# A change to a kernel

A Trainium2 kernel in raw Bass. Each change is traced through the code before it is run; then its result is given, and at the end why.

## The kernel

This version passes the check below. Parts that the changes do not touch are left out, as marked.

~~~python
from contextlib import ExitStack
from dataclasses import dataclass
import numpy as np
import concourse.bass as bass
from concourse import mybir
F32 = mybir.dt.float32
BF16 = mybir.dt.bfloat16
I32 = mybir.dt.int32
ALU = mybir.AluOpType
ACT = mybir.ActivationFunctionType
AX = mybir.AxisListType
P = 128
B, S, D = 8, 256, 128
TPB = S // P
NT = B * TPB
H, HD = 16, 8
VW = HD + 1
BIG = -1.0e30
LEAST = -3.0e38
# ... lines 20 to 22 left out
        self.sem, self.n = sem, n
# ... lines 24 to 34 left out
    def step(self, ins):
        ins.then_inc(self.count.sem, 1)
        self.k += 1
        self.eng.wait_ge(self.count.sem, self.count.now(self.b, self.k))
# ... lines 39 to 54 left out
        def sb(name, shape, dt=F32):
            return ctx.enter_context(nc.sbuf_tensor(name, shape, dt))
        self.x = sb("x_resid", [P, NT, D])
        self.ctx = sb("ctx_nat", [P, NT, D])
        self.ctxT = sb("ctx_T", [P, NT * P])
        self.stats = sb("bn_stats", [P, TPB, 6])
        self.agg = sb("bn_aggr", [P, TPB, 2])
        self.mv = sb("mean_var", [P, NT, 2])
        self.rstd = sb("rstd", [P, NT])
        self.lnv = sb("ln_var", [P, NT])
        self.eps = sb("eps_col", [P, 1])
        self.ident = sb("ident", [P, P])
        self.identb = sb("identb", [P, P], BF16)
        self.ones_row = sb("ones_row", [1, S])
        self.bias = sb("bias_rows", [1, 4, P])
# ... lines 70 to 72 left out
def layernorm_scales(nc, mem, name, sem):
    with nc.Block() as block:
        @block.scalar
        def _(act):
            act.preload_act_table_set("natural_log_exp_and_others")
            nc.scalar.activation(mem.lnv[:], mem.mv[:, :, 1], ACT.Ln, bias=mem.eps[:]).then_inc(sem, 1)
            act.wait_ge(sem, 1)
            nc.scalar.activation(mem.rstd[:], mem.lnv[:], ACT.Exp, scale=-0.5).then_inc(sem, 1)
# ... lines 81 to 83 left out
    mean = mem.mv[:, bass.ds(b * TPB, TPB), 0:1].to_broadcast([P, TPB, D])
    rstd = mem.rstd[:, bass.ds(b * TPB, TPB)].unsqueeze(2).to_broadcast([P, TPB, D])
# ... lines 86 to 110 left out
        sems = ctx.enter_context(Semaphores(nc))
        def sb(name, shape, dt=F32):
            return ctx.enter_context(nc.sbuf_tensor(name, shape, dt))
        def sem(name):
            return sems(name)
# ... lines 116 to 134 left out
        lora_done, chain = sem("lora_done"), sem("prologue_chain")
# ... lines 136 to 183 left out
            def _(sp):
                for dst, src in firsts:
                    sp.dma_start(dst, src).then_inc(first, 16)
                for dst, src in loads:
                    sp.dma_start(dst, src).then_inc(loaded, 16)
                for dst, src in late:
                    sp.dma_start(dst, src).then_inc(w["late"], 16)
# ... lines 191 to 265 left out
            def _(act):
                for i, (src, dst) in enumerate(turns):
                    if i % 2 == 0:
                        act.wait_ge(turned, i + 1)
                        nc.scalar.copy(dst, psum[i % rings][0:src.shape[1], 0:src.shape[0]]).then_inc(moved_act, 1)
# ... lines 271 to 279 left out
                nc.vector.tensor_scalar(w["low4"][:], kind[:, 2, 0:1], 4.0, None, ALU.is_equal)
                for j in range(4):
                    nc.vector.tensor_scalar(w["rows4"][:, j:j + 1], kind[:, 0, 0:1], 8.0 * j, None, ALU.is_equal)
                    last = nc.vector.tensor_scalar(w["sel4"][:, j, :], slot[:, 1, :], float(j), None, ALU.is_equal)
# ... lines 284 to 326 left out
        def _(sp):
            for dst, src in loads:
                sp.dma_start(dst, src).then_inc(w["late"], 16)
    w["late_count"] += 16 * len(loads)
def multi_head(nc, mem, w, name, *, wq=None, wq_rot=None, wk=None, wk_rot=None, wv=None, wo, bq=None, bk=None, bv=None,
# ... lines 332 to 336 left out
    RING, LAG = 4, 3
    QUADS = H // 4
    rope = wq_rot is not None
    with ExitStack() as ctx:
        sems = ctx.enter_context(Semaphores(nc))
        def sb(n, shape, dt=F32):
            return ctx.enter_context(nc.sbuf_tensor(f"{name}_{n}", shape, dt))
        def ps(n):
            return ctx.enter_context(nc.psum_tensor(f"{name}_{n}", [P, 512], F32))
# ... lines 346 to 349 left out
        qT = sb("qT", [P, S]) if wq is not None else hT
# ... lines 351 to 353 left out
        mx = sb("mx", [P, TPB, H])
        nm = w["nm"]
        probs = sb("probs", [P, RING, 2 * S])
        rec, y, yT = sb("rec", [P, TPB, H, 1]), sb("y", [P, TPB, D]), sb("yT", [P, S])
        proj = sb("proj", [P, TPB, D]) if relu else None
        if dram_mask is not None:
            mrow, mcol = sb("mrow", [P, TPB, S]), sb("mcol", [P, TPB * S])
            msum, junk = sb("msum", [P, RING, 2 * S]), sb("junk", [P, TPB, S])
        if stick:
            z, soft = w["scores"][:, 0:H * WIDTH].rearrange("p (h n) -> p h n", h=H), sb("softplus", [P, H, WIDTH])
        psT, psQ, psK, psO = ps("psT"), ps("psQ"), ps("psK"), ps("psO")
        bank = [ps(f"bank{i}") for i in range(RING)]
        O = psO[:, 0:TPB * H * VW].rearrange("p (t h e) -> p t h e", t=TPB, h=H)
        pair = psT[:, 0:S], psT[:, S:2 * S]
        ahead = wq is not None and not rope
        turned_y = psQ[:, S:2 * S] if ahead else pair[1]
        result = psK[:, S:2 * S] if ahead else psK[:, 0:S]
        scales = sems(f"{name}_scales")
        ones_set = sems(f"{name}_v_ones")
        first_chain = sems(f"{name}_first_chain")
        s_h, s_hturned, s_hT, s_cT = count("h_ready"), count("h_turned"), count("hT_ready"), count("cT_ready")
        s_proj, s_q, s_k, s_v = count("projected"), count("q_ready"), count("k_ready", H), count("v_ready")
        s_score, s_max = count("scores_done", H), count("max_done", H)
        s_mturned, s_nm = count("max_turned"), count("neg_max_ready")
        s_logit, s_prob, s_pv = count("logits_done", H), count("probs_ready", H), count("pv_done", H)
        s_y, s_yturned, s_yT, s_out, s_x = (count("y_ready"), count("y_turned"), count("yT_ready"),
                                            count("out_done"), count("x_done"))
        s_mask, s_mt, s_mcol = count("mask_loaded", 16), count("mask_turned"), count("mask_column_ready")
        s_sum = count("masked_logits", H)
        s_z, s_min, s_act, s_ln = count("z_copied", H), count("z_clamped", QUADS), count("exp_done", QUADS), count("ln_done", QUADS)
        s_soft, s_cut = count("softplus_ready", QUADS), count("softplus_masked", QUADS)
        chain = count("dve_chain", 8 + 3 * rope + relu + (wq is not None and not rope))
# ... lines 386 to 389 left out
                def _(sp):
                    s_mask.credit(sp)
                    with sp.Fori(0, B) as b:
                        sp.wait_ge(s_max.sem, s_max.before(b, H))
                        sp.dma_start(mrow[:], dram_mask[bass.ds(b, 1), 0, :, :].rearrange("a (t p) k -> p (a t) k", p=P)
                                     ).then_inc(s_mask.sem, 16)
# ... lines 396 to 422 left out
                def project(dst, lhsT, rhs, bias):
                    last = nc.tensor.matmul(dst, lhsT, rhs, start=True, stop=bias is None)
                    if bias is not None:
                        last = nc.tensor.matmul(dst, bias[0], bias[1], start=False, stop=True)
                    return last
# ... lines 428 to 482 left out
                def turn(b):
                    pe.wait_ge(s_h.sem, s_h.now(b, 1))
                    mem.settle(pe)
                    for t in range(TPB):
                        last = nc.tensor.transpose(psT[:, t * P:(t + 1) * P], h[:, t, :], mem.ident[:])
                    last.then_inc(s_hturned.sem, 1)
# ... lines 489 to 580 left out
                def keep_h(b):
                    act.wait_ge(s_hturned.sem, s_hturned.now(b, 1))
                    nc.scalar.copy(hT[:], pair[0]).then_inc(s_hT.sem, 1)
# ... lines 584 to 655 left out
                        nc.vector.tensor_scalar(kTm[:, g, :], keys, w["rows"][:, g:g + 1], None, ALU.mult).then_inc(s_k.sem, 1)
# ... lines 657 to 739 left out
def quad_heads(nc, mem, w, name, *, wq, wk, wv, wo, wq_rot=None, wk_rot=None, bq=None, bk=None, bv=None, bo=None,
               cross=False, mask, scale):
    KINDS = ((0, 0), (1, 0), (1, 1))
    SLOTS, ITEMS, SLOT = 6, 12, 32
    RING = 3
    SCORE_AT = ((0, 0), (2, 0), (2, 1), (2, 2), (0, 1), (0, 2))
    rope = wq_rot is not None
    biased = bo is not None
    with ExitStack() as ctx:
        sems = ctx.enter_context(Semaphores(nc))
        def sb(n, shape, dt=F32):
            return ctx.enter_context(nc.sbuf_tensor(f"{name}_{n}", shape, dt))
        def ps(n):
            return ctx.enter_context(nc.psum_tensor(f"{name}_{n}", [P, 512], F32))
        def sem(n):
            return sems(f"{name}_{n}")
        h = sb("h", [P, TPB, D])
        hT = sb("hT", [P, 2, S])
        qT, kT = sb("qT", [P, 3, S]), sb("kT", [P, 3, S])
        qm, km = sb("qm", [P, 3, 4, S]), sb("km", [P, 3, 4, S])
        turned = sb("roped", [P, 4, S]) if rope else None
        v = sb("v", [P, 3, TPB * H * SLOT])
        mx, part = sb("mx", [P, TPB, 4, 32]), sb("mx_part", [P, 2, 4, 4])
        hi, nm = sb("max_hi", [P, S], BF16), sb("neg_max", [P, S], BF16)
        probs = sb("probs", [P, 2, 2, 3, 512])
        raw, yT = sb("raw", [P, 2, S]), sb("yT", [P, 2, S])
        wo_rows = sb("wo_rows", [P, 2, P])
        out_bias = sb("out_bias", [P, D]) if biased else None
        psS = [ps("psS0"), ps("psS1")]
        psL = [ps(f"psL{i}") for i in range(RING)]
        psO, psM, psN = ps("psO"), ps("psM"), ps("psN")
        O = psO[:].rearrange("p (a q) -> p a q", a=2)
        scales, consts = sem("scales"), sem("consts")
        s_rows, s_rows_kept, s_biased = sem("out_rows"), sem("out_rows_kept"), sem("x_biased")
        s_h, s_turn, s_hT = sem("h_ready"), sem("h_turned"), sem("hT_ready")
        s_q, s_qT, s_k, s_kT = sem("q_projected"), sem("qT_ready"), sem("k_projected"), sem("kT_ready")
        s_qm, s_km = sem("q_masked"), sem("k_masked")
        s_vp, s_v = sem("v_projected"), sem("v_ready")
        s_score, s_red = sem("scores_filled"), sem("scores_reduced")
        s_mx, s_mxt, s_nm = sem("max_ready"), sem("max_turned"), sem("neg_max_ready")
        s_logit, s_prob, s_pv = sem("logits_filled"), sem("probs_ready"), sem("pv_done")
        s_raw, s_den, s_ln, s_rec = sem("raw_ready"), sem("sums_spread"), sem("log_ready"), sem("reciprocal_ready")
        s_yT, s_out, s_x = sem("yT_ready"), sem("out_done"), sem("x_done")
        s_rq, s_rk = sem("q_roped"), sem("k_roped")
        chain = sem("dve_chain")
        layernorm_scales(nc, mem, name, scales)
        with nc.Block() as block:
# ... lines 787 to 796 left out
                        last = nc.gpsimd.tensor_scalar(dst[:, b % 3, j, :], src[:, b % 3, :], w["rows4"][:, j:j + 1], None, ALU.mult)
# ... lines 798 to 828 left out
                        last = nc.tensor.matmul(psN[:, (a + 1) * P:(a + 2) * P], w["place"][:, a, :], wo, start=True, stop=True)
                    last.then_inc(s_rows, 1)
                def turn(b):
                    pe.wait_ge(s_h, b + 1)
                    if b >= 1:
                        pe.wait_ge(s_v, b)
                    for t in range(TPB):
                        last = nc.tensor.transpose(psM[:, t * P:(t + 1) * P], h[:, t, :], mem.ident[:])
                    last.then_inc(s_turn, 1)
# ... lines 838 to 846 left out
                def keys(b):
                    pe.wait_ge(s_rq, b + 1)
                    nc.tensor.matmul(psM[:, 0:S], wk, hT[:, b % 2, :], start=True, stop=True)
                    nc.tensor.matmul(psM[:, S:2 * S], wk_rot, hT[:, b % 2, :], start=True, stop=True).then_inc(s_k, 1)
# ... lines 851 to 860 left out
                def free_score_banks(m):
                    if m >= 1:
                        pe.wait_ge(s_red, 2 * m)
                    if m % SLOTS == 0:
                        pe.wait_ge(s_km, m // SLOTS + 1)
# ... lines 866 to 943 left out
                def spread_sums(b):
                    pe.wait_ge(s_raw, b + 1)
                    pe.wait_ge(s_nm, min(b + 2, B))
                    if b >= 1:
                        pe.wait_ge(s_x, b)
                    nc.tensor.matmul(psN[:], w["spread"][:], raw[:], start=True, stop=True).then_inc(s_den, 1)
# ... lines 950 to 1027 left out
            def _(act):
# ... lines 1029 to 1033 left out
                def keep_h(b):
                    act.wait_ge(s_turn, b + 1)
                    if b >= 2:
                        act.wait_ge(s_vp, b - 1)
                    nc.scalar.copy(hT[:, b % 2, :], psM[:, 0:S]).then_inc(s_hT, 1)
# ... lines 1039 to 1050 left out
                def keep_raw(b):
                    act.wait_ge(s_pv, 4 * (b + 1))
                    if b >= 1:
                        act.wait_ge(s_yT, b)
                    nc.scalar.copy(raw[:], O).then_inc(s_raw, 1)
# ... lines 1056 to 1067 left out
                for b in range(B):
                    for n in range(SLOTS):
                        for a in range(2):
                            half, k = divmod(n, 3)
# ... lines 1072 to 1087 left out
            def _(dve):
# ... lines 1089 to 1091 left out
                def next_h(b):
                    if b >= 1:
                        dve.wait_ge(s_turn, b)
                    xb = mem.x[:, b * TPB:(b + 1) * TPB, :]
                    mean = mem.mv[:, b * TPB:(b + 1) * TPB, 0:1].to_broadcast([P, TPB, D])
                    rstd = mem.rstd[:, b * TPB:(b + 1) * TPB].unsqueeze(2).to_broadcast([P, TPB, D])
# ... lines 1098 to 1105 left out
                def rotate_keys(b):
# ... lines 1107 to 1109 left out
                    nc.vector.tensor_tensor(turned[:, 2:4, :], psM[:].rearrange("p (a s) -> p a s", a=2), w["rope"][:],
                                            ALU.mult).then_inc(s_rk, 1)
                def keep_v(b):
                    dve.wait_ge(s_vp, b + 1)
                    if b >= 3:
                        dve.wait_ge(s_pv, 4 * (b - 2))
                    nc.vector.tensor_copy(v[:, b % 3, :].rearrange("p (g e) -> p g e", e=SLOT)[:, :, 0:HD],
                                          psM[:, 0:S].rearrange("p (g e) -> p g e", e=HD)).then_inc(s_v, 1)
                def reduce(m):
                    b, p = divmod(m, SLOTS)
                    r0, k = SCORE_AT[p]
                    for a in range(2):
                        r = r0 + a
                        dve.wait_ge(s_score, 2 * m + a + 1)
                        if k == 0:
                            if b >= 1:
                                dve.wait_ge(s_mxt, b)
# ... lines 1127 to 1129 left out
                        nc.vector.tensor_reduce(dst, psS[a][:].rearrange("p (j n) -> p j n", j=4), AX.X, ALU.max).then_inc(s_red, 1)
                def gather_max(b):
                    dve.wait_ge(s_red, ITEMS * (b + 1))
                    steps.step(nc.vector.tensor_tensor(mx[:, 1, :, 0:4], part[:, 0, :, :], part[:, 1, :, :], ALU.max))
                    nc.vector.tensor_copy(mx[:, :, :, 4:8], mx[:, :, :, 0:4]).then_inc(s_mx, 1)
                def negate(b):
                    dve.wait_ge(s_mxt, b + 1)
                    steps.step(nc.vector.tensor_scalar(hi[:], psN[:, 0:S], -1.0, None, ALU.mult))
                    steps.step(nc.vector.tensor_scalar(hi[:], hi[:], w["low4"][:, 0:1], None, ALU.mult))
                    if b >= 1:
                        dve.wait_ge(s_logit, ITEMS * b)
                    nc.vector.scalar_tensor_tensor(nm[:], psN[:, 0:S], -1.0, hi[:], ALU.mult, ALU.subtract).then_inc(s_nm, 1)
                def divide(b):
                    dve.wait_ge(s_rec, b + 1)
                    nc.vector.tensor_tensor(yT[:], yT[:], raw[:], ALU.mult).then_inc(s_yT, 1)
                def settle_x(b):
                    if biased:
                        dve.wait_ge(s_biased, b + 1)
                    dve.wait_ge(s_out, b + 1)
                    xb = mem.x[:, b * TPB:(b + 1) * TPB, :]
                    nc.vector.tensor_tensor(xb, xb, psN[:, 0:S].rearrange("p (t d) -> p t d", t=TPB), ALU.add).then_inc(s_x, 1)
                    dve.wait_ge(s_x, b + 1)
# ... lines 1152 to 1167 left out
                gather_max(0)
                reduce(SLOTS)
                negate(0)
                for b in range(B):
                    for n in range(SLOTS):
                        m = SLOTS * (b + 1) + n + 1
                        if n == 5 and b + 1 < B:
                            gather_max(b + 1)
                        if m < SLOTS * B:
                            reduce(m)
                        if n == 0 and b + 2 < B and rope:
                            rotate(b + 2)
                        if n == 1 and b + 2 < B and rope:
                            rotate_keys(b + 2)
                        if n == 2 and b + 2 < B:
                            keep_v(b + 2)
                        if n == 3 and b > 0:
                            divide(b - 1)
                        if n == 4 and b > 0:
                            settle_x(b - 1)
                        if n == 5:
                            if b + 1 < B:
                                negate(b + 1)
                            if b + 4 < B:
# ... lines 1192 to 1197 stand in the diff
    SC = float(D) ** -0.5
    with ExitStack() as ctx:
        sems = ctx.enter_context(Semaphores(nc))
        def sb(n, shape, dt=F32):
            return ctx.enter_context(nc.sbuf_tensor(f"{name}_{n}", shape, dt))
        def ps(n):
            return ctx.enter_context(nc.psum_tensor(f"{name}_{n}", [P, 512], F32))
        def count(n, k=1):
            return Count(sems(f"{name}_{n}"), k)
        h, hT = sb("h", [P, TPB, D]), sb("hT", [P, S])
        cT = None if dilated else sb("cT", [P, S])
        qT, kT = (sb("qT", [P, S]), sb("kT", [P, S])) if causal else (hT, hT if dilated else cT)
        v = h if dilated else sb("v", [P, TPB, D])
        if gnosis:
            gT, sig, mixed = sb("gT", [GN, 2, S]), sb("tanh", [P, TPB, S]), sb("mixed", [P, TPB, S])
            y, yT = sb("y", [P, TPB, D]), sb("yT", [P, S])
        mx, neg, total, rec = sb("mx", [P, TPB, 1]), sb("neg", [P, TPB]), sb("total", [P, TPB]), sb("rec", [P, TPB])
        e, eT = sb("e", [P, TPB, S]), sb("eT", [P, TPB, S])
        psT, psQ, psV, psS, psG, psE, psO, psY = (ps(n) for n in ("psT", "psQ", "psV", "psS", "psG", "psE", "psO", "psY"))
        scales = sems(f"{name}_scales")
        first_chain = sems(f"{name}_first_chain")
        s_h, s_hturned, s_hT, s_cT, s_vc = (count(n) for n in ("h_ready", "h_turned", "hT_ready", "cT_ready", "v_copied"))
        s_proj, s_kv, s_q = count("projected"), count("v_ready"), count("qk_ready")
        s_score, s_tanh, s_neg, s_exp = count("scores_done"), count("tanh_ready"), count("neg_ready"), count("exp_ready")
        s_eturned, s_eT, s_pv = count("e_turned"), count("eT_ready"), count("pv_done")
        s_y, s_yturned, s_yT, s_out, s_x = (count(n) for n in ("y_ready", "y_turned", "yT_ready", "out_done", "x_done"))
        chain = count("dve_chain", 8 + 2 * gnosis + dilated)
        layernorm_scales(nc, mem, name, scales)
        with nc.Block() as block:
            @block.gpsimd
            def _(pool):
                if not dilated:
                    s_cT.credit(pool)
                    with pool.Fori(0, B) as b:
                        pool.wait_ge(s_score.sem, s_score.before(b, 1))
                        pool.wait_ge(s_proj.sem, s_proj.before(b, 1))
                        mem.settle(pool)
                        nc.gpsimd.tensor_copy(cT[:], mem.ctxT[:, bass.ds(b * S, S)]).then_inc(s_cT.sem, 1)
            @block.tensor
            def _(pe):
                for c in (s_hturned, s_proj, s_score, s_eturned, s_pv, s_yturned, s_out):
                    c.credit(pe)
                def turn(b):
                    pe.wait_ge(s_h.sem, s_h.now(b, 1))
                    pe.wait_ge(s_hT.sem, s_hT.before(b, 1))
# ... lines 1243 to 1246 left out
                def projections(b):
                    pe.wait_ge(s_hT.sem, s_hT.now(b, 1))
# ... lines 1249 to 1263 left out
                def batch(b, final):
                    if dilated:
                        pe.wait_ge(s_hT.sem, s_hT.now(b, 1))
# ... lines 1267 to 1271 left out
                    for t in range(TPB):
                        at = psS[:, t * S:t * S + KEYS[t]]
                        last = nc.tensor.matmul(at, qT[:, t * P:(t + 1) * P], kT[:, 0:KEYS[t]], start=True, stop=gnosis,
                                                skip_group_check=True)
# ... lines 1276 to 1341 left out
                def keep_h(b):
                    act.wait_ge(s_hturned.sem, s_hturned.now(b, 1))
                    act.wait_ge(s_score.sem, s_score.before(b, 1))
                    nc.scalar.copy(hT[:], psT[:, 0:S]).then_inc(s_hT.sem, 1)
# ... lines 1346 to 1444 left out
def normalize_and_turn(nc, mem, w, name, hT, h_all=None, router=None):
    with ExitStack() as ctx:
        sems = ctx.enter_context(Semaphores(nc))
        def sb(n, shape, dt=F32):
            return ctx.enter_context(nc.sbuf_tensor(f"{name}_{n}", shape, dt))
# ... lines 1450 to 1452 left out
        psT = ctx.enter_context(nc.psum_tensor(f"{name}_psT", [P, 512], F32))
# ... lines 1454 to 1521 left out
def turn_scaled(nc, mem, w, name, h_all, score, hsT):
    with ExitStack() as ctx:
# ... lines 1524 to 1527 left out
        psT = ctx.enter_context(nc.psum_tensor(f"{name}_psX", [P, 512], F32))
# ... lines 1529 to 1531 left out
            def _(dve):
                s_hs.credit(dve)
                with dve.Fori(0, B) as b:
                    dve.wait_ge(s_turned.sem, s_turned.before(b, 1))
                    nc.vector.tensor_tensor(hs[:], tile2(h_all, b), score[:, bass.ds(b * TPB, TPB)].unsqueeze(2).to_broadcast([P, TPB, D]),
                                            ALU.mult).then_inc(s_hs.sem, 1)
# ... lines 1538 to 1548 left out
            def _(act):
                s_kept.credit(act)
                with act.Fori(0, B) as b:
                    act.wait_ge(s_turned.sem, s_turned.now(b, 1))
                    mem.settle(act)
                    nc.scalar.copy(hsT[:, bass.ds(b * S, S)], psT[:, 0:S]).then_inc(s_kept.sem, 1)
def experts(nc, mem, w, name, members, func, gates=None, stats=True):
# ... lines 1556 to 1561 left out
    with ExitStack() as ctx:
        sems = ctx.enter_context(Semaphores(nc))
        def sb(n, shape, dt=F32):
            return ctx.enter_context(nc.sbuf_tensor(f"{name}_{n}", shape, dt))
        def ps(n):
            return [ctx.enter_context(nc.psum_tensor(f"{name}_{n}{i}", [P, 512], F32)) for i in range(2)]
# ... lines 1568 to 1664 left out
def route_expert_choice(nc, mem, w, name, logits, gates, E, keep):
    with ExitStack() as ctx:
        sems = ctx.enter_context(Semaphores(nc))
        def sb(n, shape, dt=F32):
            return ctx.enter_context(nc.sbuf_tensor(f"{name}_{n}", shape, dt))
        def sem(n):
            return sems(f"{name}_{n}")
        R = B * E
# ... lines 1673 to 1706 left out
            def _(act):
                act.wait_ge(chain, 2)
                nc.scalar.activation(ex[:], ex[:], ACT.Exp).then_inc(e_done, 1)
# ... lines 1710 to 1727 left out
def route_top2(nc, mem, w, name, logits, gates, E, capacity):
    with ExitStack() as ctx:
        sems = ctx.enter_context(Semaphores(nc))
        def sb(n, shape, dt=F32):
            return ctx.enter_context(nc.sbuf_tensor(f"{name}_{n}", shape, dt))
        def sem(n):
            return sems(f"{name}_{n}")
        wide = [P, NT, E]
        probs, rest, equal, count = sb("probs", wide), sb("rest", wide), sb("equal", wide), sb("count", wide)
# ... lines 1737 to 1739 left out
        ahead = sb("ahead", [P, NT, E])
        psR = ctx.enter_context(nc.psum_tensor(f"{name}_psR", [P, 2, NT, E], F32))
        chain, e_done, ranked = sem("chain"), sem("exp_done"), sem("ranked")
        with nc.Block() as block:
            @block.scalar
            def _(act):
                nc.scalar.activation(probs[:], logits[:], ACT.Exp, scale=-1.0).then_inc(e_done, 1)
            @block.tensor
            def _(pe):
                pe.wait_ge(chain, 14)
                nc.tensor.matmul(psR[:, 0, :, :], w["earlier"][:], count[:], start=True, stop=True)
                nc.tensor.matmul(psR[:, 1, :, :], w["ones"][:], count[:], start=True, stop=True).then_inc(ranked, 1)
# ... lines 1752 to 1775 left out
def route_top1(nc, mem, w, name, logits, gates, score, E):
    with ExitStack() as ctx:
        sems = ctx.enter_context(Semaphores(nc))
        def sb(n, shape, dt=F32):
            return ctx.enter_context(nc.sbuf_tensor(f"{name}_{n}", shape, dt))
        def sem(n):
            return sems(f"{name}_{n}")
        top, key, equal = sb("top", [P, NT, 1]), sb("key", [P, NT, 1]), sb("equal", [P, NT, E])
        chain, e_done = sem("chain"), sem("exp_done")
        with nc.Block() as block:
            @block.vector
            def _(dve):
                steps = Chain(dve, Count(chain, 0))
                first_best(nc, steps, w, logits[:], top[:], equal[:], key[:], gates[:], E)
                dve.wait_ge(e_done, 1)
                steps.step(nc.vector.tensor_scalar(score[:], score[:], 1.0, None, ALU.add))
                steps.step(nc.vector.reciprocal(score[:], score[:]))
            @block.scalar
            def _(act):
                act.wait_ge(chain, 1)
                nc.scalar.activation(score[:], top[:, :, 0], ACT.Exp, scale=-1.0).then_inc(e_done, 1)
def decoder(nc, dram, out):
    with ExitStack() as ctx:
        def sb(name, shape, dt=F32):
            return ctx.enter_context(nc.sbuf_tensor(name, shape, dt))
# ... lines 1801 to 1829 left out
        w["late"] = ctx.enter_context(nc.semaphore("experts_loaded"))
# ... lines 1831 to 1836 left out
        quad_heads(nc, mem, w, "L0a", wq=W0[:, 0:P], wk=W0[:, P:2 * P], wv=W0[:, 2 * P:3 * P], wo=w["L0_attn_w_proj"][:],
                   bq=0, bk=1, bv=2, bo=0, mask=causal, scale=qk)
        quad_heads(nc, mem, w, "L0x", wq=w["L0_xattn_Wq"][:], wk=w["L0_xattn_Wk"][:], wv=w["L0_xattn_Wv"][:],
                   wo=w["L0_xattn_Wo"][:], bq=3, bk=4, bv=5, bo=1, cross=True, mask=trinity, scale=qk)
        with nc.sbuf_tensor("hT0", [P, NT * P], F32) as hT:
            normalize_and_turn(nc, mem, w, "L0n", hT)
            experts(nc, mem, w, "L0f", [(hT, w["L0_ffn_w_gate"][:], w["L0_ffn_w_up"][:], w["L0_ffn_w_down"][:], None)], ACT.Silu)
        multi_head(nc, mem, w, "L1a", wq=w["L1_attn_Wq"][:], wk=w["L1_attn_Wk"][:], wv=w["L1_attn_Wv"][:],
                   wo=w["L1_attn_Wo"][:], scale=qk, stick=True)
        single_head(nc, mem, w, "L1x", "gnosis")
        with nc.sbuf_tensor("hT1", [P, NT * P], F32) as hT, nc.sbuf_tensor("logits1", [P, NT, 8], F32) as logits, \
                nc.sbuf_tensor("gates1", [P, NT, 8], F32) as gates:
            normalize_and_turn(nc, mem, w, "L1n", hT, router=(w["L1_ffn_gate_w"][:], 8, logits))
            route_expert_choice(nc, mem, w, "L1r", logits, gates, 8, int(2.0 * S / 8))
            experts(nc, mem, w, "L1f", [(hT, w["L1_ffn_w1"][:, e, :], None, w["L1_ffn_w2"][:, e, :, :], e) for e in range(8)],
                    ACT.Gelu, gates)
        load_last_experts(nc, w, dram)
        quad_heads(nc, mem, w, "L2a", wq=w["L2_attn_Wq"][:], wq_rot=w["L2_attn_Wq_rot"][:], wk=w["L2_attn_Wk"][:],
                   wk_rot=w["L2_attn_Wk_rot"][:], wv=w["L2_attn_Wv"][:], wo=w["L2_attn_Wo"][:], mask=causal, scale=qk)
        single_head(nc, mem, w, "L2x", "causal")
        with nc.sbuf_tensor("hT2", [P, NT * P], F32) as hT, nc.sbuf_tensor("logits2", [P, NT, 16], F32) as logits, \
                nc.sbuf_tensor("gates2", [P, NT, 16], F32) as gates:
            normalize_and_turn(nc, mem, w, "L2n", hT, router=(w["L2_ffn_gate_w"][:], 16, logits))
            route_top2(nc, mem, w, "L2r", logits, gates, 16, int(1.25 * B * S * 2 / 16))
# ... lines 1861 to 1868 stand in the diff
            normalize_and_turn(nc, mem, w, "L3n", hT, h_all, router=(w["L3_ffn_router_w"][:], 8, logits))
            route_top1(nc, mem, w, "L3r", logits, gates, score, 8)
            turn_scaled(nc, mem, w, "L3s", h_all, score, hsT)
            members = [(hsT, w["L3_ffn_gate"][:, e, :], w["L3_ffn_up"][:, e, :], w["L3_ffn_down"][:, e, :, :], e) for e in range(8)]
            members += [(hT, w["L3_ffn_gate"][:, 8, :], w["L3_ffn_up"][:, 8, :], w["L3_ffn_down"][:, 8, :, :], None)]
            experts(nc, mem, w, "L3f", members, ACT.Silu, gates, stats=False)
        stored = ctx.enter_context(nc.semaphore("stored"))
        with nc.Block() as block:
            @block.sync
            def _(sp):
                sp.dma_start(out.rearrange("b (t p) d -> p (b t) d", p=P), mem.x[:]).then_inc(stored, 16)
                sp.wait_ge(stored, 16)
_INS = ["x", "ctx_1024", "mask_Bx1xSxS2_ff0", "L0_attn_w_attn", "L0_attn_b_attn", "L0_attn_la_attn", "L0_attn_lb_attn",
        "L0_attn_w_proj", "L0_attn_b_proj", "L0_attn_la_proj", "L0_attn_lb_proj", "L0_xattn_Wq", "L0_xattn_bq",
        "L0_xattn_Wk", "L0_xattn_bk", "L0_xattn_Wv", "L0_xattn_bv", "L0_xattn_Wo", "L0_xattn_bo", "L0_ffn_w_gate",
        "L0_ffn_w_up", "L0_ffn_w_down", "L1_attn_Wq", "L1_attn_Wk", "L1_attn_Wv", "L1_attn_Wo", "L1_xattn_Wgq",
        "L1_xattn_bgq", "L1_xattn_Wgk", "L1_xattn_bgk", "L1_xattn_w_gate", "L1_xattn_b_gate", "L1_xattn_Wh",
        "L1_xattn_bh", "L1_ffn_gate_w", "L1_ffn_w1", "L1_ffn_w2", "L2_attn_Wq", "L2_attn_Wk", "L2_attn_Wv", "L2_attn_Wo",
        "L2_xattn_Wq", "L2_xattn_Wk", "L2_xattn_Wv", "L2_ffn_gate_w", "L2_ffn_w1", "L2_ffn_w2", "L3_xattn_wo_w",
# ... lines 1888 to 1890 left out
def rope_table():
    inv = (1.0 / ROPE_BASE ** (np.arange(0, HD, 2, dtype=np.float32) / HD)).astype(np.float32)
# ... lines 1893 to 1911 left out
~~~

## The check

Each version is built for the chip and then run in the instruction-level simulator with its race detector on. The run must end, and the outputs must be finite and agree with the reference within bounds. A version can fail by a data race, a semaphore race, a deadlock, NaN or inf, wrong values, a read of memory that it has not written, or a refusal by the build. The simulator fills memory that was never written with NaN and refuses most reads of bytes that still belong to an earlier tile.

## Change 1, to the kernel above

~~~diff
--- before.py
+++ after.py
@@ -1192,6 +1192,368 @@
                                 next_h(b + 4)
                 divide(B - 1)
                 settle_x(B - 1)
+def masked_heads(nc, mem, w, name, *, wo, bo, dram_mask, probs_at):
+    SLOTS, ITEMS, SLOT = 8, 16, 32
+    RING, PARTS = 3, 3
+    SCORE_AT = ((0, 0), (2, 0), (2, 1), (2, 2), (2, 3), (0, 1), (0, 2), (0, 3))
+    with ExitStack() as ctx:
+        sems = ctx.enter_context(Semaphores(nc))
+        def sb(n, shape, dt=F32):
+            return ctx.enter_context(nc.sbuf_tensor(f"{name}_{n}", shape, dt))
+        def ps(n):
+            return ctx.enter_context(nc.psum_tensor(f"{name}_{n}", [P, 512], F32))
+        def sem(n):
+            return sems(f"{name}_{n}")
+        h, qT = sb("h", [P, TPB, D]), sb("qT", [P, 3, S])
+        qm, km = sb("qm", [P, 3, 4, S]), sb("km", [P, 2, 4, S])
+        v = sb("v", [P, 2, TPB * H * SLOT])
+        mrow, rest = sb("mask_rows", [P, 2, TPB, S]), sb("mask_rest", [P, TPB, S])
+        parts = sb("mask_parts", [P, 2, PARTS, TPB, S], BF16)
+        junk = sb("junk", [P, 2, S])
+        mx = sb("mx", [P, TPB, 4, 32])
+        hi, nm = sb("max_hi", [P, S], BF16), sb("neg_max", [P, S], BF16)
+        probs = probs_at.rearrange("p (f a k n) -> p f a k n", f=2, a=2, k=4)
+        raw, yT = sb("raw", [P, 2, S]), sb("yT", [P, 2, S])
+        wo_rows, out_bias, proj = sb("wo_rows", [P, 2, P]), sb("out_bias", [P, D]), sb("proj", [P, TPB, D])
+        psS = [ps("psS0"), ps("psS1")]
+        psL = [ps(f"psL{i}") for i in range(RING)]
+        psO, psM, psN = ps("psO"), ps("psM"), ps("psN")
+        O = psO[:].rearrange("p (a q) -> p a q", a=2)
+        scales, consts = sem("scales"), sem("consts")
+        s_rows, s_rows_kept = sem("out_rows"), sem("out_rows_kept")
+        s_mask, s_split, s_rest = sem("mask_loaded"), sem("mask_split"), sem("mask_rest")
+        s_h, s_turn, s_hT = sem("h_ready"), sem("h_turned"), sem("hT_ready")
+        s_qm, s_km, s_v = sem("q_masked"), sem("k_masked"), sem("v_ready")
+        s_score, s_red = sem("scores_filled"), sem("scores_reduced")
+        s_mx, s_mxt, s_nm = sem("max_ready"), sem("max_turned"), sem("neg_max_ready")
+        s_logit, s_prob, s_pv = sem("logits_filled"), sem("probs_ready"), sem("pv_done")
+        s_raw, s_den, s_ln, s_rec = sem("raw_ready"), sem("sums_spread"), sem("log_ready"), sem("reciprocal_ready")
+        s_yT, s_out, s_x = sem("yT_ready"), sem("out_done"), sem("x_done")
+        chain = sem("dve_chain")
+        layernorm_scales(nc, mem, name, scales)
+        with nc.Block() as block:
+            @block.sync
+            def _(sp):
+                for b in range(B):
+                    if b >= 2:
+                        sp.wait_ge(s_red, ITEMS * (b - 1))
+                        sp.wait_ge(s_split, b - 1)
+                    sp.dma_start(mrow[:, b % 2, :, :], dram_mask[b, 0, :, :].rearrange("(t p) k -> p t k", p=P)).then_inc(s_mask, 16)
+            @block.gpsimd
+            def _(pool):
+                nc.gpsimd.memset(v[:], 0.0).then_inc(consts, 1)
+                nc.gpsimd.memset(mx[:], 0.0).then_inc(consts, 1)
+                pool.wait_ge(consts, 2)
+                for i in range(2):
+                    at = v[:, i, :].rearrange("p (g e) -> p g e", e=SLOT)
+                    nc.gpsimd.memset(at[:, :, HD:VW], 1.0).then_inc(consts, 1)
+                def split(b):
+                    pool.wait_ge(s_mask, 16 * (b + 1))
+                    if b >= 2:
+                        pool.wait_ge(s_logit, ITEMS * (b - 1))
+                    at = parts[:, b % 2, :, :, :]
+                    nc.gpsimd.tensor_scalar(rest[:], mrow[:, b % 2, :, :], LEAST, None, ALU.max).then_inc(s_rest, 1)
+                    pool.wait_ge(s_rest, 5 * b + 1)
+                    nc.gpsimd.tensor_copy(at[:, 0, :, :], rest[:]).then_inc(s_rest, 1)
+                    pool.wait_ge(s_rest, 5 * b + 2)
+                    nc.gpsimd.tensor_tensor(rest[:], rest[:], at[:, 0, :, :], ALU.subtract).then_inc(s_rest, 1)
+                    pool.wait_ge(s_rest, 5 * b + 3)
+                    nc.gpsimd.tensor_copy(at[:, 1, :, :], rest[:]).then_inc(s_rest, 1)
+                    pool.wait_ge(s_rest, 5 * b + 4)
+                    nc.gpsimd.tensor_tensor(at[:, 2, :, :], rest[:], at[:, 1, :, :], ALU.subtract).then_inc(s_rest, 1)
+                    pool.wait_ge(s_rest, 5 * b + 5)
+                    pool.sem_inc(s_split, 1)
+                def keep_v(b):
+                    if b >= 2:
+                        pool.wait_ge(s_pv, 4 * (b - 1))
+                    pool.wait_ge(consts, 4)
+                    nc.gpsimd.tensor_copy(v[:, b % 2, :].rearrange("p (g e) -> p g e", e=SLOT)[:, :, 0:HD],
+                                          mem.ctx[:, b * TPB:(b + 1) * TPB, :].rearrange("p t (h e) -> p (t h) e", e=HD)).then_inc(s_v, 1)
+                def keys(b):
+                    if b >= 2:
+                        pool.wait_ge(s_score, ITEMS * (b - 1))
+                    for j in range(4):
+                        last = nc.gpsimd.tensor_scalar(km[:, b % 2, j, :], mem.ctxT[:, b * S:(b + 1) * S], w["rows4"][:, j:j + 1], None, ALU.mult)
+                    last.then_inc(s_km, 1)
+                def queries(b):
+                    pool.wait_ge(s_hT, b + 1)
+                    if b >= 3:
+                        pool.wait_ge(s_logit, ITEMS * (b - 2))
+                    for j in range(4):
+                        last = nc.gpsimd.tensor_scalar(qm[:, b % 3, j, :], qT[:, b % 3, :], w["rows4"][:, j:j + 1], None, ALU.mult)
+                    last.then_inc(s_qm, 1)
+                keys(0)
+                keys(1)
+                for b in range(2):
+                    queries(b)
+                    split(b)
+                    keep_v(b)
+                for b in range(2, B):
+                    keys(b)
+                    queries(b)
+                    split(b)
+                    keep_v(b)
+            @block.tensor
+            def _(pe):
+                def out_rows():
+                    nc.tensor.matmul(psN[:, 0:D], mem.ones_row[0:1, 0:P], mem.bias[0:1, bo, :], start=True, stop=True)
+                    for a in range(2):
+                        last = nc.tensor.matmul(psN[:, (a + 1) * P:(a + 2) * P], w["place"][:, a, :], wo, start=True, stop=True)
+                    last.then_inc(s_rows, 1)
+                def turn(b):
+                    pe.wait_ge(s_h, b + 1)
+                    if b >= 1:
+                        pe.wait_ge(s_hT, b)
+                    for t in range(TPB):
+                        last = nc.tensor.transpose(psM[:, t * P:(t + 1) * P], h[:, t, :], mem.ident[:])
+                    last.then_inc(s_turn, 1)
+                def free_score_banks(m):
+                    if m >= 1:
+                        pe.wait_ge(s_red, 2 * m)
+                    if m % SLOTS == 0:
+                        pe.wait_ge(s_km, m // SLOTS + 1)
+                        pe.wait_ge(s_hT, m // SLOTS + 1)
+                def score(m, a):
+                    b, p = divmod(m, SLOTS)
+                    r0, k = SCORE_AT[p]
+                    t, pair = divmod(k, 2)
+                    rows = slice(32 * (r0 + a), 32 * (r0 + a) + 32)
+                    nc.tensor.matmul(psS[a][:], qT[rows, b % 3, t * P:(t + 1) * P], km[rows, b % 2, 2 * pair:2 * pair + 2, :],
+                                     start=True, stop=True).then_inc(s_score, 1)
+                def logits(b, n, a):
+                    half, k = divmod(n, 4)
+                    u, pair = divmod(k, 2)
+                    bank = psL[(ITEMS * b + 2 * n + a) % RING]
+                    rows = slice(32 * (2 * half + a), 32 * (2 * half + a) + 32)
+                    nc.tensor.matmul(bank[:], mem.ctxT[rows, b * S + u * P:b * S + (u + 1) * P], qm[rows, b % 3, 2 * pair:2 * pair + 2, :],
+                                     start=True, stop=False, skip_group_check=True)
+                def shift(b, n):
+                    half, k = divmod(n, 4)
+                    for j in range(2):
+                        for a in range(2):
+                            bank = psL[(ITEMS * b + 2 * n + a) % RING]
+                            rows = slice(32 * (2 * half + a), 32 * (2 * half + a) + 32)
+                            nc.tensor.matmul(bank[:, j * S:(j + 1) * S], w["sel4"][rows, 2 * (k % 2) + j, :], nm[rows, :],
+                                             start=False, stop=False, skip_group_check=True)
+                def hide(b, n, a):
+                    u = n % 4 // 2
+                    at = psL[(ITEMS * b + 2 * n + a) % RING][:].rearrange("p (a q) -> p a q", a=2)
+                    two = mem.identb[:].unsqueeze(1).to_broadcast([P, 2, P])
+                    for t in range(TPB):
+                        for i in range(PARTS):
+                            last = nc.tensor.matmul(at[:, :, t * P:(t + 1) * P], parts[:, b % 2, i, t, u * P:(u + 1) * P], two,
+                                                    start=False, stop=i == PARTS - 1, skip_group_check=True)
+                    last.then_inc(s_logit, 1)
+                def weigh(b, r):
+                    half, odd = divmod(r, 2)
+                    pe.wait_ge(s_prob, ITEMS * b + 2 * (4 * half + 3) + odd + 1)
+                    pe.wait_ge(s_v, b + 1)
+                    if r == 0 and b >= 1:
+                        pe.wait_ge(s_raw, b)
+                    for t in range(TPB):
+                        for j in range(4):
+                            at = (t * H + 4 * r + j) * SLOT - 16 * odd
+                            last = nc.tensor.matmul(O[32 * j:32 * j + 32, half, :], v[:, b % 2, at:at + 32],
+                                                    probs[:, half, odd, 2 * t + j // 2, (j % 2) * S:(j % 2) * S + S],
+                                                    start=t == 0 and odd == 0, stop=t == 1 and odd == 1, skip_group_check=True)
+                    last.then_inc(s_pv, 1)
+                def turn_max(b):
+                    pe.wait_ge(s_mx, b + 1)
+                    if b >= 2:
+                        pe.wait_ge(s_x, b - 1)
+                    if b == 0:
+                        pe.wait_ge(s_rows_kept, 1)
+                    for t in range(TPB):
+                        last = nc.tensor.transpose(psN[:, t * P:(t + 1) * P], mx[:, t, :, :].rearrange("p r c -> p (r c)"), mem.ident[:])
+                    last.then_inc(s_mxt, 1)
+                def spread_sums(b):
+                    pe.wait_ge(s_raw, b + 1)
+                    pe.wait_ge(s_nm, min(b + 2, B))
+                    if b >= 1:
+                        pe.wait_ge(s_x, b)
+                    nc.tensor.matmul(psN[:], w["spread"][:], raw[:], start=True, stop=True).then_inc(s_den, 1)
+                def project(b):
+                    pe.wait_ge(s_yT, b + 1)
+                    for t in range(TPB):
+                        for a in range(2):
+                            last = nc.tensor.matmul(psN[:, t * P:(t + 1) * P], yT[:, a, t * P:(t + 1) * P], wo_rows[:, a, :],
+                                                    start=a == 0, stop=a == 1)
+                    last.then_inc(s_out, 1)
+                out_rows()
+                for b in range(2):
+                    turn(b)
+                for m in range(SLOTS + 1):
+                    free_score_banks(m)
+                    for a in range(2):
+                        score(m, a)
+                    if m == SLOTS - 1:
+                        turn_max(0)
+                for b in range(B):
+                    for n in range(SLOTS):
+                        m = SLOTS * (b + 1) + n + 1
+                        i = ITEMS * b + 2 * n
+                        ahead = m < SLOTS * B
+                        if n == 0:
+                            pe.wait_ge(s_qm, b + 1)
+                            pe.wait_ge(s_split, b + 1)
+                        if i + 2 > RING:
+                            pe.wait_ge(s_prob, i + 2 - RING)
+                        if ahead:
+                            free_score_banks(m)
+                        for a in range(2):
+                            logits(b, n, a)
+                        if ahead:
+                            for a in range(2):
+                                score(m, a)
+                        if n == 0:
+                            pe.wait_ge(s_nm, b + 1)
+                        shift(b, n)
+                        for a in range(2):
+                            hide(b, n, a)
+                        if n == 0 and b > 0:
+                            weigh(b - 1, 2)
+                        if n == 1 and b > 0:
+                            weigh(b - 1, 3)
+                        if n == 2 and b + 2 < B:
+                            turn(b + 2)
+                        if n == 3 and b > 0:
+                            spread_sums(b - 1)
+                        if n == 4:
+                            weigh(b, 0)
+                        if n == 5:
+                            weigh(b, 1)
+                        if n == 6 and b > 0:
+                            project(b - 1)
+                        if n == 7 and b + 1 < B:
+                            turn_max(b + 1)
+                weigh(B - 1, 2)
+                weigh(B - 1, 3)
+                spread_sums(B - 1)
+                project(B - 1)
+            @block.scalar
+            def _(act):
+                act.preload_act_table_set("natural_log_exp_and_others")
+                act.wait_ge(s_rows, 1)
+                nc.scalar.copy(out_bias[:], psN[:, 0:D])
+                nc.scalar.copy(wo_rows[:], psN[:, P:3 * P].rearrange("p (a n) -> p a n", a=2)).then_inc(s_rows_kept, 1)
+                def keep_h(b):
+                    act.wait_ge(s_turn, b + 1)
+                    if b >= 3:
+                        act.wait_ge(s_score, ITEMS * (b - 2))
+                        act.wait_ge(s_qm, b - 2)
+                    nc.scalar.copy(qT[:, b % 3, :], psM[:, 0:S]).then_inc(s_hT, 1)
+                def keep_raw(b):
+                    act.wait_ge(s_pv, 4 * (b + 1))
+                    if b >= 1:
+                        act.wait_ge(s_yT, b)
+                    nc.scalar.copy(raw[:], O).then_inc(s_raw, 1)
+                def invert(b):
+                    act.wait_ge(s_den, b + 1)
+                    if b >= 1:
+                        act.wait_ge(s_out, b)
+                    nc.scalar.activation(yT[:], psN[:].rearrange("p (a q) -> p a q", a=2), ACT.Ln).then_inc(s_ln, 1)
+                    act.wait_ge(s_ln, b + 1)
+                    nc.scalar.activation(yT[:], yT[:], ACT.Exp, scale=-1.0).then_inc(s_rec, 1)
+                for b in range(2):
+                    keep_h(b)
+                for b in range(B):
+                    for n in range(SLOTS):
+                        for a in range(2):
+                            half, k = divmod(n, 4)
+                            i = ITEMS * b + 2 * n + a
+                            act.wait_ge(s_logit, i + 1)
+                            if b >= 1:
+                                act.wait_ge(s_pv, 4 * (b - 1) + 2 * half + a + 1)
+                            nc.scalar.activation(probs[:, half, a, k, :], psL[i % RING][:], ACT.Exp).then_inc(s_prob, 1)
+                        if n == 1 and b > 0:
+                            keep_raw(b - 1)
+                        if n == 2 and b + 2 < B:
+                            keep_h(b + 2)
+                        if n == 3 and b > 0:
+                            invert(b - 1)
+                keep_raw(B - 1)
+                invert(B - 1)
+            @block.vector
+            def _(dve):
+                steps = Chain(dve, Count(chain, 0))
+                dve.wait_ge(scales, 2)
+                dve.wait_ge(consts, 4)
+                def next_h(b):
+                    if b >= 1:
+                        dve.wait_ge(s_turn, b)
+                    xb = mem.x[:, b * TPB:(b + 1) * TPB, :]
+                    mean = mem.mv[:, b * TPB:(b + 1) * TPB, 0:1].to_broadcast([P, TPB, D])
+                    rstd = mem.rstd[:, b * TPB:(b + 1) * TPB].unsqueeze(2).to_broadcast([P, TPB, D])
+                    steps.step(nc.vector.tensor_tensor(h[:], xb, mean, ALU.subtract))
+                    nc.vector.tensor_tensor(h[:], h[:], rstd, ALU.mult).then_inc(s_h, 1)
+                def reduce(m):
+                    b, p = divmod(m, SLOTS)
+                    r0, k = SCORE_AT[p]
+                    t, pair = divmod(k, 2)
+                    dve.wait_ge(s_mask, 16 * (b + 1))
+                    if b >= 1:
+                        dve.wait_ge(s_mxt, b)
+                    for a in range(2):
+                        dve.wait_ge(s_score, 2 * m + a + 1)
+                        if m or a:
+                            dve.wait_ge(s_red, 2 * m + a)
+                        for i in range(2):
+                            last = nc.vector.tensor_tensor_reduce(out=junk[:, i, :], in0=psS[a][:, i * S:(i + 1) * S],
+                                                                  in1=mrow[:, b % 2, t, :], scale=1.0, scalar=LEAST, op0=ALU.add,
+                                                                  op1=ALU.max, accum_out=mx[:, t, r0 + a, 2 * pair + i:2 * pair + i + 1])
+                        last.then_inc(s_red, 1)
+                def gather_max(b):
+                    dve.wait_ge(s_red, ITEMS * (b + 1))
+                    nc.vector.tensor_copy(mx[:, :, :, 4:8], mx[:, :, :, 0:4]).then_inc(s_mx, 1)
+                def negate(b):
+                    dve.wait_ge(s_mxt, b + 1)
+                    steps.step(nc.vector.tensor_scalar(hi[:], psN[:, 0:S], -1.0, None, ALU.mult))
+                    steps.step(nc.vector.tensor_scalar(hi[:], hi[:], w["low4"][:, 0:1], None, ALU.mult))
+                    if b >= 1:
+                        dve.wait_ge(s_logit, ITEMS * b)
+                    nc.vector.scalar_tensor_tensor(nm[:], psN[:, 0:S], -1.0, hi[:], ALU.mult, ALU.subtract).then_inc(s_nm, 1)
+                def divide(b):
+                    dve.wait_ge(s_rec, b + 1)
+                    nc.vector.tensor_tensor(yT[:], yT[:], raw[:], ALU.mult).then_inc(s_yT, 1)
+                def settle_x(b):
+                    dve.wait_ge(s_out, b + 1)
+                    dve.wait_ge(s_rows_kept, 1)
+                    xb = mem.x[:, b * TPB:(b + 1) * TPB, :]
+                    steps.step(nc.vector.tensor_tensor(proj[:], psN[:, 0:S].rearrange("p (t d) -> p t d", t=TPB),
+                                                       out_bias[:].unsqueeze(1).to_broadcast([P, TPB, D]), ALU.add))
+                    nc.vector.scalar_tensor_tensor(xb, proj[:], 0.0, xb, ALU.max, ALU.add).then_inc(s_x, 1)
+                    dve.wait_ge(s_x, b + 1)
+                    for t in range(TPB):
+                        last = nc.vector.bn_stats(mem.stats[:, t, :], mem.x[:, b * TPB + t, :])
+                    steps.step(last)
+                    for t in range(TPB):
+                        last = nc.vector.bn_aggr(mem.mv[:, b * TPB + t, :], mem.stats[:, t, :])
+                    steps.step(last)
+                for b in range(3):
+                    next_h(b)
+                for m in range(SLOTS):
+                    reduce(m)
+                gather_max(0)
+                reduce(SLOTS)
+                negate(0)
+                for b in range(B):
+                    for n in range(SLOTS):
+                        m = SLOTS * (b + 1) + n + 1
+                        if n == 7 and b + 1 < B:
+                            gather_max(b + 1)
+                        if m < SLOTS * B:
+                            reduce(m)
+                        if n == 4 and b > 0:
+                            divide(b - 1)
+                        if n == 6 and b > 0:
+                            settle_x(b - 1)
+                        if n == 7:
+                            if b + 1 < B:
+                                negate(b + 1)
+                            if b + 3 < B:
+                                next_h(b + 3)
+                divide(B - 1)
+                settle_x(B - 1)
 def single_head(nc, mem, w, name, kind):
     gnosis, causal, dilated = kind == "gnosis", kind == "causal", kind == "dilated"
     KEYS = (P, S) if causal else (S, S)
@@ -1861,8 +2223,7 @@
             experts(nc, mem, w, "L2f", [(hT, w["L2_ffn_w1"][:, e, :], None, w["L2_ffn_w2"][:, e, :, :], e) for e in range(16)],
                     ACT.Gelu, gates)
         single_head(nc, mem, w, "L3a", "dilated")
-        multi_head(nc, mem, w, "L3x", wo=w["L3_xattn_wo_w"][:], bo=3, cross=True, lower=False,
-                   dram_mask=dram["mask_Bx1xSxS2_ff0"], scale=1.0, relu=True)
+        masked_heads(nc, mem, w, "L3x", wo=w["L3_xattn_wo_w"][:], bo=3, dram_mask=dram["mask_Bx1xSxS2_ff0"], probs_at=w["scores"][:])
         with nc.sbuf_tensor("hT3", [P, NT * P], F32) as hT, nc.sbuf_tensor("hsT3", [P, NT * P], F32) as hsT, \
                 nc.sbuf_tensor("h3", [P, NT, D], F32) as h_all, nc.sbuf_tensor("logits3", [P, NT, 8], F32) as logits, \
                 nc.sbuf_tensor("gates3", [P, NT, 8], F32) as gates, nc.sbuf_tensor("score3", [P, NT], F32) as score:
~~~

### Trace

1. The hunks in order.
 - Hunk 1 adds `masked_heads`. New SBUF: `h`, `qT` (3 slots), `qm` (3), `km` (2), `v` (2), `mrow` (2), `rest`, `parts` (2, bf16), `junk`, `mx`, `hi`, `nm`, `raw`, `yT`, `wo_rows`, `out_bias`, `proj`. `probs` is a view of `w["scores"]`. PSUM: `psS` 2, `psL` 3, `psO`, `psM`, `psN`. About 28 semaphores; streams on SP, Pool, PE, ACT and DVE.
 - Hunk 2 replaces the `multi_head` call for L3x by `masked_heads`, with `bo=3` and the DRAM mask. The old local `mrow`, `msum` and their waits go with it.

2. Space. PSUM is 2+3+3 = 8 banks of 2 KiB, exactly the eight. New SBUF is 1024+3072+12288+8192+8192+4096+2048+6144+2048+1024+1024+4096+1024+512+1024 = 55808 bytes a partition. `quad_heads` takes more (its `qm`, `km` and `probs` alone are 49152, `v` 12288), so the growth closes. `probs` needs 16 × 512 = 8192 columns of `w["scores"]`; its allocation is left out.

3. Do the heads line up? `score` gives [128 queries, 2 heads × 256 keys] and `reduce` adds `mrow[:, b % 2, t, :]` per query row, with `accum_out` at `mx[:, t, r0 + a, 2 * pair + i]`. `SCORE_AT` covers r0 in {0, 2} and k in 0..3: 8 items, 16 banks a batch. `logits` writes [keys u, 2 heads × 256 queries]. `hide` multiplies `parts[..., t, u*P:...]`, transposed as stationary operand, by the identity, giving mask[q, k] at [k, q]. `weigh` reads `probs[:, half, odd, 2*t + j//2]`, which matches k = 2u + pair. For odd r the slice starts 16 columns early, so values land at rows 16..24. These agree.

4. Accumulation in `psO`: `start=t == 0 and odd == 0` clears bits over the whole bank of a quadrant. Half 0 is finished by `weigh(b,1)` at n=5 before half 1 starts at n=0 of the next batch, so no open group loses bits. In `psL`, `logits` starts over all 512 columns, and `shift` and `hide` add to it. Row tiles for a=0 and a=1 go to different banks. These close.

5. Is the split mask finite? `LEAST` is -3.0e38, inside bf16's range, and three parts recover the fp32 value. The chain through `s_rest` waits 5b+1 to 5b+5, each after its own single increment. `pool.sem_inc(s_split, 1)` follows the last wait. Each `rest` write follows its earlier readers.

6. Ring waits, with b=3, n=2: i = 52, and PE waits `s_prob` ≥ 54-3 = 51. Bank 52%3 was last used by 49 and 53%3 by 50, so 51 exps done (0..50) is right. `act.wait_ge(s_pv, 4*(b-1)+2*half+a+1)` for b=3, half=0, a=0 is 9, reached by `weigh(2,0)`. First trip: i=0 waits for nothing, i=2 waits for 1. Last: i=126 waits for 125. Closed.

7. Slots. `keys(2)` waits `s_score` 16, all of batch 0. `queries(3)` waits `s_logit` 16. `keep_h(3)` waits `s_score` 16 and `s_qm` 1. `split(2)` waits `s_logit` 16, so both readers of `parts` slot 0 are done. `keep_v(2)` waits `s_pv` 4. All equal the last reader.

8. Can the loop cycle? At b=0, n=7, PE asks `s_red` 32, `s_km` 3, `s_hT` 3. Pool reaches `keys(2)` after `keep_v(1)`, which needs no later PE work; `keep_h(2)` ran at n=2. PE then issues score(16), its hides and `turn_max(1)`. DVE runs `gather_max(1)` on `s_red` 32, then `reduce(16)` waits `s_mxt` 2, then `negate(1)` waits `s_logit` 16. Each need is already issued. Middle trip b=3: `spread_sums(2)` at n=3 waits `s_raw` 3 (`keep_raw(2)` at n=1), `s_nm` 4 and `s_x` 2; `divide(2)` follows at n=4, `project(2)` and `settle_x(2)` at n=6, and `turn_max(4)` waits `s_x` 3. Tail at b=7: `weigh(7,2)`, `weigh(7,3)`, `keep_raw(7)`, `spread_sums` on `s_nm` 8, `invert`, `divide`, `project`, `settle_x`. No cycle.

9. `psN` passes from out_rows (`s_rows_kept`) to turn_max, negate (`s_nm`), spread (`s_den`), Ln, then project through `s_yT`, then settle (`s_x`). `mx` is rewritten only after `s_mxt`, and `junk` after `s_red` 2m+a. `tensor_tensor_reduce` has one PSUM input, which is legal.

10. The mask load. SP runs `for b in range(B)`, with the gate only `if b >= 2:`, and each `sp.dma_start(mrow[:, b % 2, :, :], ...)` has `.then_inc(s_mask, 16)`. So the b=0 and b=1 transfers are issued back to back with no wait between them, on one semaphore. Readers wait `pool.wait_ge(s_mask, 16 * (b + 1))` and `dve.wait_ge(s_mask, 16 * (b + 1))`, for b=0 the value 16. Can 16 be met other than by DMA 0? The Trainium skill's DMA page states that a DMA's 16 is a sum of per-engine +1s (on HWDGE the sequencer writes any unused remainder at once), and that with two DMAs in flight on one semaphore the wait for the first can pass on early increments of the second. With 15 from DMA 0 and 1 from DMA 1 the semaphore is 16 while part of `mrow` slot 0 has not landed.

11. Does another wait order it? SP never waits on `s_mask`. Pool's `split(0)` is preceded by `keys`, which touches no mask, and `s_hT`, which is independent. DVE's `reduce(0)` has only `s_mask` and `s_score`. At b=2 the gate is `s_red` 16 and `s_split` 1, both from batch 0, so DMA 2 can also be in flight with DMA 1 while the wait for 32 is pending. The same holds for each later pair. The removed `multi_head` kept a single `mrow`, with SP gated on `s_max.before(b, H)` before each load. The new two-slot run-ahead has no such separation, and two slots protect the bytes but not the count.

12. Weighing. Slot, bank and order checks close. The shared `s_mask` with two loads in flight is present on every run, at the first wait, and is a wait that different increments can meet. If the checker treats queue DMAs as completing in order, the version would go through. The width of `w["scores"]` remains unseen. The forecast is a semaphore race on `s_mask`.

Verdict before the run: it fails with a semaphore race (chance of passing: 27 in 100).

### Result

The version failed with a semaphore race.

~~~text
SemaphoreRace: Pool (I-11975) waits for semaphore $106 L3x_mask_loaded >= 16, which can be met by SP (I-11934) (incremented it to 16) and also by SP (I-11935) (incremented it to 32): on hardware the wait may pass after either.
~~~

## Trying a fix

Step 10 found it: Pool's wait for 16 on L3x_mask_loaded can be met by I-11934, taking it to 16, or by I-11935, taking it to 32. Each mask slot needs its own semaphore and count, which keeps the two-slot run-ahead; a wait between the loads would remove it.

~~~diff
--- before.py
+++ after.py
@@ -1222,5 +1222,6 @@
         scales, consts = sem("scales"), sem("consts")
         s_rows, s_rows_kept = sem("out_rows"), sem("out_rows_kept")
-        s_mask, s_split, s_rest = sem("mask_loaded"), sem("mask_split"), sem("mask_rest")
+        s_mask = [sem("mask_loaded0"), sem("mask_loaded1")]
+        s_split, s_rest = sem("mask_split"), sem("mask_rest")
         s_h, s_turn, s_hT = sem("h_ready"), sem("h_turned"), sem("hT_ready")
         s_qm, s_km, s_v = sem("q_masked"), sem("k_masked"), sem("v_ready")
@@ -1239,5 +1240,5 @@
                         sp.wait_ge(s_red, ITEMS * (b - 1))
                         sp.wait_ge(s_split, b - 1)
-                    sp.dma_start(mrow[:, b % 2, :, :], dram_mask[b, 0, :, :].rearrange("(t p) k -> p t k", p=P)).then_inc(s_mask, 16)
+                    sp.dma_start(mrow[:, b % 2, :, :], dram_mask[b, 0, :, :].rearrange("(t p) k -> p t k", p=P)).then_inc(s_mask[b % 2], 16)
             @block.gpsimd
             def _(pool):
@@ -1249,5 +1250,5 @@
                     nc.gpsimd.memset(at[:, :, HD:VW], 1.0).then_inc(consts, 1)
                 def split(b):
-                    pool.wait_ge(s_mask, 16 * (b + 1))
+                    pool.wait_ge(s_mask[b % 2], 16 * (b // 2 + 1))
                     if b >= 2:
                         pool.wait_ge(s_logit, ITEMS * (b - 1))
@@ -1491,5 +1492,5 @@
                     r0, k = SCORE_AT[p]
                     t, pair = divmod(k, 2)
-                    dve.wait_ge(s_mask, 16 * (b + 1))
+                    dve.wait_ge(s_mask[b % 2], 16 * (b // 2 + 1))
                     if b >= 1:
                         dve.wait_ge(s_mxt, b)
~~~

Loads b and b + 2 share a semaphore, but the second is issued only after `s_red` and `s_split` show that DVE and Pool passed their waits for the first. Each count then has one source: 16, 32, 48, 64 per slot. One more semaphore is used, with no new wait or cycle. The remaining risk is a second fault hidden by the first, in the new accumulation, the mask values or the unseen width of `w["scores"]`. Chance of passing: 83 in 100.

The patched version passed the check.

The passing run confirms the cause named in the first and only try, and with it the slot semaphores as the cure; the check found no second fault. The slots, the two-slot run-ahead and every other wait stay as the change set them, at the price of one more semaphore. The try says that a wait between the loads would remove the run-ahead, which is too strong: if SP waited only for load b to land, load b + 1 could still be issued before the readers of load b were done, and only the overlap of the two transfers would be lost. The patched version was not run on a chip, and the values are shown only for the check's inputs.

## Why change 1 failed

The rule comes from the message and from the Trainium skill's DMA page: up to 16 engines finish independently, so early increments of one DMA can fill the count that a wait meant for another on the same semaphore. The page asks for one semaphore per in-flight slot. Before the change, `multi_head` had a single `mrow`, and SP waited on `s_max.before(b, H)` ahead of each load, which likely kept a load behind the readers of the one before.

A chip could be harmed too: that page reports stale partitions seen on trn2 from this pattern in one test program. This kernel was not run on a chip.

The trace in hindsight. The forecast was right. Step 10 decided it, by pairing the ungated first two loads with the wait for 16; step 11 showed that no other wait orders them and that later pairs repeat it. One statement in step 11 is false, without effect on the verdict: `reduce(0)` does not have only `s_mask` and `s_score`, since at a=1 it also waits `s_red` for 1, which DVE itself signals and which orders no load. Step 2 left the width of `w["scores"]` open, and step 11's remark on the removed `s_max.before(b, H)` gate rests on a `Count` whose lines are left out. The patched version passed with the same `probs_at`, slots, rings and waits apart from `s_mask`, which settles for the simulator the doubts about space, cycles, the `psO` groups and, on the check's inputs, the mask split. The message settles step 12's doubt about whether the checker treats queue DMAs as completing in order.

To carry over. When a change turns a single DMA buffer into two slots loaded ahead, check, for each wait meant for one load alone, that the next DMA on the same semaphore is ordered after that wait or after the increments that the wait counts; a slot gate two trips back protects the bytes but not the count.
